# A change to a kernel

A Trainium2 kernel in raw Bass. Each change is traced through the code before it is run; then its result is given, and at the end why.

## The inputs

The reference program's inputs, by name, type and shape:

~~~text
x: float32 [64, 64, 256]
ctx_2048: float32 [64, 64, 256]
L0_xattn_q_w: float32 [256, 2048]
L0_xattn_q_b: float32 [2048]
L0_xattn_k_w: float32 [256, 2048]
L0_xattn_k_b: float32 [2048]
L0_xattn_v_w: float32 [256, 2048]
L0_xattn_v_b: float32 [2048]
L0_xattn_ki_w: float32 [256, 2048]
L0_xattn_ki_b: float32 [2048]
L0_xattn_vi_w: float32 [256, 2048]
L0_xattn_vi_b: float32 [2048]
L0_xattn_o_w: float32 [2048, 256]
L0_xattn_o_b: float32 [256]
L0_xattn_nq_s: float32 [2048]
L0_xattn_nkt_s: float32 [2048]
L0_xattn_nki_s: float32 [2048]
L0_ffn_ln_w: float32 [256]
L0_ffn_ln_b: float32 [256]
L0_ffn_W1: float32 [1024, 256]
L0_ffn_b1: float32 [1024]
L0_ffn_W2: float32 [256, 1024]
L0_ffn_b2: float32 [256]
~~~

## The kernel

This version passes the check below. Parts that the changes do not touch are left out, as marked.

~~~python
from contextlib import ExitStack
import concourse.bass as bass
from concourse import mybir
F32 = mybir.dt.float32
F16 = mybir.dt.float16
BF16 = mybir.dt.bfloat16
I32 = mybir.dt.int32
ALU = mybir.AluOpType
ACT = mybir.ActivationFunctionType
AX_X = mybir.AxisListType.X
P = 128
SEQ = 64
DIM = 256
KC = DIM // P
HEADS = 16
HEAD = 128
INNER = HEADS * HEAD
FF = 4 * DIM
FC = FF // P
TILE = 512
BLOCKS = TILE // P
QUAD = 4
GROUP = 32
# ... lines 24 to 29 left out
class Item:
    def __init__(self, value, first=None, last=None):
        self.value = value
        self.first = value if first is None else first
        self.last = self.first if last is None else last
    def __add__(self, k):
        return Item(self.value + k, self.first + k, self.last + k)
    def exists(self, total):
        inside = 0 <= self.first < total
        assert inside == (0 <= self.last < total), "a loop's turns have the same pieces of work"
        return inside
def passes(high_a, low_a, high_b, low_b):
    return ((high_a, high_b), (high_a, low_b), (low_a, high_b))
def build(nc, x, ctx_in, q_w, q_b, ki_w, ki_b, vi_w, vi_b, o_w, o_b, nq_s, nki_s,
# ... lines 44 to 48 left out
    n_blocks = tokens // P
# ... lines 50 to 54 left out
    with ExitStack() as keep:
        def sb(name, shape, dt, stack=keep):
            return stack.enter_context(nc.sbuf_tensor(name, shape, dt))
        def sem(name, stack=keep):
            return stack.enter_context(nc.semaphore(name))
# ... lines 60 to 67 left out
        gram_row = sb("gram_row", [P, 2 * DIM], F32)
        gram_const = sb("gram_const", [P, 2], F32)
        vecs = sb("vecs", [P, 5 * HEADS], F32)
        out_bias = sb("out_bias", [P, DIM], F32)
        b1_row = sb("b1_row", [P, FF], F32)
        b2_row = sb("b2_row", [P, DIM], F32)
        lnw_row = sb("lnw_row", [P, DIM], F32)
        lnb_row = sb("lnb_row", [P, DIM], F32)
        ident = sb("ident", [P, P], F32)
        ident_b = sb("ident_b", [P, P], BF16)
        ident_h = sb("ident_h", [P, P], F16)
        same_batch = sb("same_batch", [P, P], F32)
        spread = sb("spread", [P, 2, P], F32)
        diag_of = sb("diag_of", [P, SEQ], F32)
        minus_half = sb("minus_half", [P, 2], F32)
        bank = [keep.enter_context(nc.psum_tensor(f"bank{i}", [P, 512], F32)) for i in range(8)]
# ... lines 84 to 95 left out
def setup(nc, k):
    bank = k["bank"]
    ident, ident_b, vecs = k["ident"], k["ident_b"], k["vecs"]
    with ExitStack() as ctx:
        def sb(name, shape, dt):
            return ctx.enter_context(nc.sbuf_tensor(name, shape, dt))
        def sem(name):
            return ctx.enter_context(nc.semaphore(name))
        names = ["k", "q", "v", "o"]
        raw = {n: sb(f"raw_{n}", [P, KC * INNER], F32) for n in names}
# ... lines 106 to 108 left out
        w2_raw = sb("w2_raw", [P, KC * FF], F32)
        amax, expo, add, top = (sb(n, [P, FC * DIM // GROUP], F32) for n in ("amax", "expo", "add", "top"))
        nq_row = sb("nq_row", [P, INNER], F32)
        nk_row = sb("nk_row", [P, INNER], F32)
        vec_rows = sb("vec_rows", [5 * HEADS, HEAD], F32)
        wT = sb("wT", [P, HEADS, DIM + 1], F32)
        ob_row = sb("ob_row", [P, DIM], F32)
        corner = sb("corner", [P, P], F32)
        cols = sb("cols", [P, KC], F32)
        diag = sb("diag", [P, DIM], F32)
        squares = sb("squares", [P, 2 * HEADS], F32)
        square_sum = sb("square_sum", [P, 2], F32)
        ones = sb("ones", [P, P], F32)
        w_q = nk_row[:].bitcast(BF16)
        w1_q, w2_q = w_q[:, 0:FC * DIM], w_q[:, FC * DIM:2 * FC * DIM]
        loaded = {n: sem(f"loaded_{n}") for n in names}
        w1_loaded, w2_loaded = sem("w1_loaded"), sem("w2_loaded")
        vec_loaded, rows_loaded, norms_loaded = sem("vec_loaded"), sem("rows_loaded"), sem("norms_loaded")
        masks, ones_set = sem("masks"), sem("ones_set")
        vecs_mm, vecs_ready, bias_column = sem("vecs_mm"), sem("vecs_ready"), sem("bias_column")
        squared = sem("squared")
# ... lines 130 to 132 left out
        const_mm, obias_mm, obias_out = sem("const_mm"), sem("obias_mm"), sem("obias_out")
        column_out, diag_out, row_mm, row_out = sem("column_out"), sem("diag_out"), sem("row_mm"), sem("row_out")
        split_hi, split_lo = sem("split_hi"), sem("split_lo")
        scaled = sem("scaled")
        quant = sem("quant")
        ff_turned, ff_out = sem("ff_turned"), sem("ff_out")
        sources = {"k": "ki_w", "q": "q_w", "v": "vi_w", "o": "o_w"}
        n_turns = HEADS // 2
# ... lines 141 to 148 stand in the diff
                def load(n):
                    width = INNER if n != "o" else DIM
# ... lines 151 to 156 stand in the diff
                load("v")
# ... lines 158 to 173 stand in the diff
                    for t in range(1, n_turns, 2):
                        act.wait_ge(turned, order * n_turns + t + 1)
                        act.activation(wT[:, 2 * t:2 * t + 2, 0:DIM], bank[t % 2][:].rearrange("p (h n) -> p h n", h=2),
                                       ACT.Identity).then_inc(turned_odd, 1)
                def gram_high(order, g):
                    act.wait_ge(corner_mm, order + 1)
                    for c in range(KC):
                        act.activation(k["gram_h"][:, g, c, :], gram_banks[order][c][:, 0:DIM],
                                       ACT.Identity).then_inc(gram_hi, 1)
                turned_evacuation(0)
# ... lines 184 to 191 stand in the diff
                high_parts("k")
                gram_high(1, 0)
                for t in range(4):
                    act.wait_ge(ff_turned, t + 1)
                    src = bank[t % 2][:].bitcast(BF16)
                    dst = k["w1T"][:, t, :] if t < 2 else k["w2T"][:, 4 * (t - 2):4 * (t - 1), :].rearrange("p k n -> p (k n)")
                    act.activation(dst, src, ACT.Identity).then_inc(ff_out, 1)
            @block.gpsimd
            def _(pool):
                for t in (k["minus_half"], ident, k["same_batch"]):
                    pool.memset(t[:], -0.5 if t is k["minus_half"] else 0.0).then_inc(ones_set, 1)
                pool.memset(k["spread"][:], 0.0).then_inc(ones_set, 1)
                pool.memset(k["diag_of"][:], 0.0).then_inc(ones_set, 1)
                pool.memset(ones[:], 1.0).then_inc(ones_set, 1)
# ... lines 206 to 209 left out
                pool.tensor_copy(ident_b[:], ident[:]).then_inc(masks, 1)
                pool.tensor_copy(k["ident_h"][:], ident[:]).then_inc(masks, 1)
                for b in range(2):
                    rows = slice(b * SEQ, (b + 1) * SEQ)
                    pool.wait_ge(masks, 3 + 4 * b)
                    pool.memset(k["same_batch"][rows, rows], 1.0).then_inc(masks, 1)
                    pool.tensor_copy(k["diag_of"][rows, :], ident[rows, rows]).then_inc(masks, 1)
                    pool.tensor_copy(k["spread"][rows, b, 0:SEQ], ident[rows, rows]).then_inc(masks, 1)
                    pool.tensor_copy(k["spread"][rows, b, SEQ:P], ident[rows, rows]).then_inc(masks, 1)
                pool.wait_ge(masks, 11)
# ... lines 220 to 235 stand in the diff
                        dve.tensor_copy(wT[:, 2 * t:2 * t + 2, 0:DIM],
                                        bank[t % 2][:].rearrange("p (h n) -> p h n", h=2)).then_inc(turned_even, 1)
                def to_diagonal(i, sources, factor):
                    if i >= 1:
                        dve.wait_ge(row_mm, i)
                    for c, src in enumerate(sources):
                        dve.tensor_copy(cols[:, c:c + 1], src).then_inc(column_out, 1)
                    dve.wait_ge(column_out, KC * (i + 1))
# ... lines 244 to 254 stand in the diff
                                          ALU.subtract).then_inc(gram_lo, 1)
# ... lines 256 to 262 stand in the diff
                    dve.tensor_reduce(amax[:], grouped(w[:]), AX_X, ALU.max, apply_absolute_value=True).then_inc(quant, 1)
                    quantise_constants(dve, quant, base + 1, amax[:], expo[:], add[:], top[:])
                    dve.wait_ge(quant, base + 4)
                    dve.tensor_tensor(grouped(w[:]), grouped(w[:]), per_group(add[:]), ALU.add).then_inc(quant, 1)
                    dve.wait_ge(quant, base + 5)
                    dve.tensor_tensor(grouped(w[:]), grouped(w[:]), per_group(add[:]), ALU.subtract).then_inc(quant, 1)
# ... lines 269 to 296 stand in the diff
            def _(pe):
                def row_from_diagonal(i):
# ... lines 299 to 312 stand in the diff
                        if done >= 1:
                            pe.wait_ge(turned_even if t % 2 == 0 else turned_odd, done)
                        for h in range(2):
                            for c in range(KC):
                                mm = pe.transpose(bank[t % 2][:, (2 * h + c) * P:(2 * h + c + 1) * P],
# ... lines 318 to 323 stand in the diff
                    for c in range(KC):
                        for h in range(HEADS):
# ... lines 326 to 343 stand in the diff
                    pe.wait_ge(quant, QSTEPS * (t // 2 + 1))
                    dst = bank[t % 2][:].bitcast(BF16)
                    for i in range(8):
                        if t < 2:
                            src = w1_q[:, i * DIM + t * P:i * DIM + (t + 1) * P]
                        else:
                            kk, a = 4 * (t - 2) + i // 2, i % 2
                            src = w2_q[:, a * FF + kk * P:a * FF + (kk + 1) * P]
                        mm = pe.transpose(dst[:, i * P:(i + 1) * P], src, ident_b[:])
                    mm.then_inc(ff_turned, 1)
def main(nc, k):
    (wq_h, wq_l, wk_h, wk_l, wv_h, wv_l, wo_h, wo_l) = (k[n] for n in (
        "wq_h", "wq_l", "wk_h", "wk_l", "wv_h", "wv_l", "wo_h", "wo_l"))
    w1T, w2T, gram_h, gram_l, gram_row, gram_const = (k[n] for n in (
        "w1T", "w2T", "gram_h", "gram_l", "gram_row", "gram_const"))
    vecs, out_bias, b1_row, b2_row, lnw_row, lnb_row = (k[n] for n in (
        "vecs", "out_bias", "b1_row", "b2_row", "lnw_row", "lnb_row"))
    ident, ident_b, ident_h, same_batch, spread, diag_of, minus_half = (k[n] for n in (
        "ident", "ident_b", "ident_h", "same_batch", "spread", "diag_of", "minus_half"))
    x_rows, c_rows, out_rows = k["x_rows"], k["c_rows"], k["out_rows"]
    n_blocks, n_heads, n_pairs, n_tiles = k["n_blocks"], k["n_heads"], k["n_pairs"], k["n_tiles"]
    bank_s, bank_t, bank_prep, bank_ff = k["bank"][4:]
    with ExitStack() as ctx:
        def sb(name, shape, dt):
            return ctx.enter_context(nc.sbuf_tensor(name, shape, dt))
        def sem(name):
# ... lines 370 to 375 stand in the diff
        c_in = sb("c_in", [P, 2, DIM], F32)
        xn = sb("xn", [P, 2, DIM], F32)
        ln_stats, ln_mv, ln_rstd = sb("ln_stats", [P, 6], F32), sb("ln_mv", [P, 2], F32), sb("ln_rstd", [P, 1], F32)
        waiter = sb("waiter", [P, 1], F32)
        gy = sb("gy", [P, 2 * DIM], F32)
        ssq, ms, rms = sb("ssq", [P, 2], F32), sb("ms", [P, 2], F32), sb("rms", [P, 2], F32)
        rk_diag, f_block = sb("rk_diag", [P, SEQ], F32), sb("f_block", [P, SEQ], F32)
        factors = sb("factors", [P, 2 * TILE], F32)
        q_h, q_l = sb("q_h", [P, 2, 8, P], F16), sb("q_l", [P, 2, 8, P], F16)
# ... lines 385 to 391 left out
        p_T = sb("p_T", [P, 2, 2, 2, BLOCKS, 2, SEQ], F16)
# ... lines 393 to 411 left out
        zeroed = sem("zeroed")
        x_moved, c_moved = sem("x_moved"), sem("c_moved")
# ... lines 414 to 419 left out
        xc_mm, gy_mm, fb_mm, fs_mm = (sem(n) for n in ("xc_mm", "gy_mm", "fb_mm", "fs_mm"))
        xc_hi, xc_lo = sem("xc_hi"), sem("xc_lo")
        ln_step, ln_pow, xn_done = sem("ln_step"), sem("ln_pow"), sem("xn_done")
        xres = sem("xres")
        gy_step, rms_pow, diag_done, fb_done, fs_done = (sem(n) for n in ("gy_step", "rms_pow", "diag_done", "fb_done", "fs_done"))
# ... lines 425 to 430 left out
        LN_STEPS, GY_STEPS, FA_STEPS, FA2_STEPS, FQ_STEPS, GQ_STEPS, OUT_STEPS = 3, 5, 3, 3, 4, 4, 2
        def at_tile(turn, per, k):
            return Item(turn.value * per + k, turn.first * per + k, turn.last * per + k)
        def block_of(turn, u, ahead):
            u += ahead
            return at_tile(turn, BLOCKS, u), turn + u // BLOCKS, u % BLOCKS
# ... lines 437 to 440 left out
        def need(eng, semaphore, item, total, per=1, step=None):
            if item.exists(total):
                eng.wait_ge(semaphore, item.value * per + (per if step is None else step))
        def half_count(b, u):
            return b.value * 8 + (16 - 8 * u)
        def prob_halves(parity_, i):
            rows = slice(i * SEQ, (i + 1) * SEQ)
            src = bank_t[rows, :].bitcast(F16).rearrange("p (m q) -> p m q", q=SEQ)
# ... lines 449 to 451 left out
        def move(eng, copy, dst, src, turn, chunk0, done):
            if turn.exists(n_tiles):
                need(eng, xc_lo, at_tile(turn, BLOCKS, BLOCKS - 1), n_blocks)
                copy(dst[:, :, chunk0:chunk0 + KC, :], src[:, :, chunk0:chunk0 + KC, :]).then_inc(done, 1)
        def turns(eng, body):
            for lo, hi in ((0, 1), (1, 2), (2, 3), (3, n_tiles - 2), (n_tiles - 2, n_tiles - 1), (n_tiles - 1, n_tiles)):
                if hi - lo == 1:
                    body(Item(lo))
                else:
                    with eng.Fori(lo, hi) as i:
                        body(Item(i, lo, hi - 1))
            for t in range(n_tiles, n_tiles + 2):
                body(Item(t))
        with nc.Block() as block:
            @block.sync
            def _(sp):
                def load(b, turn, u):
                    if not b.exists(n_blocks):
                        return
                    need(sp, gy_step, b + -2, n_blocks, GY_STEPS, 3)
                    need(sp, y_done, b + -RING, n_blocks)
                    rows = bass.ds(b.value * P, P)
                    sp.dma_start(ring(turn, u), x_rows[rows, :]).then_inc(x_in[u % 2], 16)
                    sp.dma_start(c_in[:, u % 2, :], c_rows[rows, :]).then_inc(c_arr[u % 2], 16)
                for b in range(6):
                    load(*block_of(Item(0), 0, b))
                def body(turn):
                    for u in range(BLOCKS):
                        load(*block_of(turn, u, 6))
                        b, _, v = block_of(turn, u, -8)
                        if b.exists(n_blocks):
                            need(sp, y_done, b, n_blocks)
                            sp.dma_start(out_rows[bass.ds(b.value * P, P), :], y_out[:, v % 2, :]).then_inc(stored[v % 2], 16)
                turns(sp, body)
                for u in range(2):
                    sp.wait_ge(stored[u], 16 * (n_blocks // 2))
            @block.tensor
            def _(pe):
                def project(dst, w_h, w_l, j, chunk0):
                    for c in range(KC):
                        cols = slice(c * INNER + j * HEAD, c * INNER + (j + 1) * HEAD)
                        for i, (w, t) in enumerate(passes(w_h, w_l, xc_h, xc_l)):
                            mm = pe.matmul(dst[:], w[:, cols], tile_chunk(t, chunk0 + c),
# ... lines 495 to 533 left out
                def head_values(n, pair, quad_end, bank_a, u, s):
# ... lines 535 to 539 left out
                    for b in range(BLOCKS):
                        for i, (v, p) in enumerate(passes(v_h, v_l, 0, 1)):
                            mm = pe.matmul(bank_a[:, b * P:(b + 1) * P], v[:, u, b, s * HEAD:(s + 1) * HEAD],
                                           p_T[:, s // 2, p, s % 2, b, :, :], start=i == 0, stop=i == 2)
                    mm.then_inc(av_mm, 1)
                def out_block(n, quad_end, bank_o, quad, s):
# ... lines 546 to 550 left out
                    for h in range(QUAD):
                        head = QUAD * quad + h
                        for i, (a, w) in enumerate(passes(a_h, a_l, wo_h, wo_l)):
                            mm = pe.matmul(bank_o[:, 0:DIM], a[:, quad % 2, h, s * P:(s + 1) * P],
                                           w[:, head * DIM:(head + 1) * DIM],
                                           start=h == 0 and i == 0, stop=h == QUAD - 1 and i == 2)
                    mm.then_inc(o_mm, 1)
                def turn_probs(pair):
# ... lines 559 to 561 left out
                    need(pe, p_out, pair + -1, n_pairs, 2)
                    turned = bank_t[:].bitcast(F16).rearrange("p (i h b q) -> p i h b q", i=2, h=2, b=BLOCKS)
                    for i, part in enumerate((probs_h, probs_l)):
# ... lines 565 to 598 stand in the diff
                    if b.exists(n_blocks):
                        need(pe, fq_done, b, n_blocks)
                        need(pe, up_done, b + -1, n_blocks, 2)
                        need(pe, out_step, b + -2, n_blocks, OUT_STEPS, 1)
                        dst = bank_ff[:].bitcast(BF16)
                        for c in range(KC):
                            mm = pe.transpose(dst[:, c * P:(c + 1) * P], h_q[:, c * P:(c + 1) * P], ident_b[:])
                        mm.then_inc(ft1_mm, 1)
                def ff_up(b, half):
                    if b.exists(n_blocks):
# ... lines 609 to 611 left out
                        for c in range(KC):
                            mm = pe.matmul(bank_ff[:], h_T[:, c * P:(c + 1) * P], w1T[:, c, half * 512:(half + 1) * 512],
                                           start=c == 0, stop=c == KC - 1)
                        mm.then_inc(fl1_mm, 1)
                def ff_turn_mid(b):
                    if b.exists(n_blocks):
# ... lines 618 to 620 left out
                        dst = bank_ff[:].bitcast(BF16)
                        for c in range(FC):
                            mm = pe.transpose(dst[:, c * P:(c + 1) * P], g_q[:, c * P:(c + 1) * P], ident_b[:])
# ... lines 624 to 631 left out
                def body(turn):
                    for j in range(HEADS):
# ... lines 634 to 650 left out
                        if s == 1:
                            gram_block(ahead, u)
                            ff_up(fresh + -1, 1)
                        if s == 2:
                            ff_turn_mid(fresh + -2)
                        if s == 3:
                            key_factors(ahead)
# ... lines 658 to 671 stand in the diff
                def turned_out(j, i):
                    dst, src = prob_halves(((j - 3) // 2) % 2, i)
                    act.activation(dst, src, ACT.Identity).then_inc(p_out, 1)
                def body(turn):
                    for j in range(HEADS):
                        u, s = j // QUAD, j % QUAD
                        n = at_tile(turn, HEADS, j)
                        fresh = block_of(turn, u, -6)[0]
                        if n.exists(n_heads):
                            need(act, q_mm, n, n_heads)
                            half = slice((j % 2) * SEQ, (j % 2 + 1) * SEQ)
                            act.activation(q_h[:, j % 2, :, half], product_bank(j, "q")[:].rearrange("p (b t) -> p b t", t=SEQ),
                                           ACT.Identity, bias=vecs[:, j:j + 1]).then_inc(q_hi, 1)
# ... lines 685 to 703 left out
                        if s == 0 and b.exists(n_blocks):
                            need(act, ft1_mm, b, n_blocks)
                            act.activation(h_T[:], bank_ff[:].bitcast(BF16)[:, 0:DIM], ACT.Identity).then_inc(hT_done, 1)
# ... lines 707 to 716 left out
                        if s == 0:
                            inputs_high(turn, block_of(turn, u, 4)[0], u)
                        b = fresh + -2
                        if s == 2 and b.exists(n_blocks):
                            need(act, ft2_mm, b, n_blocks)
                            act.activation(g_T[:], bank_ff[:].bitcast(BF16), ACT.Identity).then_inc(gT_done, 1)
                        pair = at_tile(turn, 8, (j - 3) // 2)
# ... lines 724 to 740 stand in the diff
                def by_batch(ap):
                    return ap[:].rearrange("p (b t) -> p b t", t=SEQ)
                def over_keys(ap):
                    return ap[:].unsqueeze(2).to_broadcast([P, 8, SEQ])
                def inverse_root(dst, src, cols):
                    return pool.tensor_tensor(dst, src, minus_half[:, 0:cols], ALU.pow)
                def ln_power(b):
                    if b.exists(n_blocks):
                        need(pool, ln_step, b, n_blocks, LN_STEPS)
                        inverse_root(ln_rstd[:], ln_mv[:, 1:2], 1).then_inc(ln_pow, 1)
                def rms_power(b):
                    if b.exists(n_blocks):
                        need(pool, gy_step, b, n_blocks, GY_STEPS)
                        inverse_root(rms[:], ms[:], 2).then_inc(rms_pow, 1)
                def norm_rows(dst, centred, src, mv, rstd, b, step):
                    pool.tensor_tensor(centred, src, mv[:, 0:1].to_broadcast([P, DIM]), ALU.subtract).then_inc(step, 1)
                    need(pool, step, b, n_blocks)
                    return pool.tensor_tensor(dst, centred, rstd[:].to_broadcast([P, DIM]), ALU.mult)
                def block_norm(b, block_turn, u):
                    if b.exists(n_blocks):
                        need(pool, ln_pow, b, n_blocks)
                        need(pool, gy_step, b + -2, n_blocks, GY_STEPS, 3)
                        norm_rows(xn[:, u % 2, :], xn[:, u % 2, :], ring(block_turn, u), ln_mv, ln_rstd, b, xn_step).then_inc(xn_done, 1)
                        need(pool, xn_done, b, n_blocks)
                        x_b = ring(block_turn, u)
                        pool.tensor_tensor(x_b, x_b, out_bias[:], ALU.add).then_inc(xres, 1)
                def inner_norm(b, u):
# ... lines 768 to 770 left out
                    pool.tensor_tensor(ln_out[:], ln_out[:], lnw_row[:], ALU.mult).then_inc(h_step, 1)
                    need(pool, h_step, b, n_blocks, 2)
                    pool.tensor_tensor(h_in[:], ln_out[:], lnb_row[:], ALU.add).then_inc(h_done, 1)
                def round_groups(tmp, src, add, b, step):
                    pool.tensor_tensor(grouped(tmp[:]), grouped(src[:]), per_group(add[:]), ALU.add).then_inc(step, 1)
                    need(pool, step, b, n_blocks, 2, 1)
                    pool.tensor_tensor(grouped(tmp[:]), grouped(tmp[:]), per_group(add[:]), ALU.subtract).then_inc(step, 1)
                def body(turn):
                    for j in range(HEADS):
# ... lines 780 to 799 left out
                        if s == 0 and b.exists(n_blocks):
# ... lines 801 to 803 left out
                            _, block_turn, place = block_of(turn, u, -6)
# ... lines 805 to 820 left out
                        if s == 3:
                            block_norm(*block_of(turn, u, 5))
                            b, block_turn, _ = block_of(turn, u, -8)
                            if b.exists(n_blocks):
                                need(pool, out_step, b, n_blocks, OUT_STEPS)
                                before = b + -2
# ... lines 827 to 842 stand in the diff
                def low(dst, src, high, done):
                    dve.tensor_tensor(dst, src, high, ALU.subtract).then_inc(done, 1)
                def ln_block(b, block_turn, u):
                    if b.exists(n_blocks):
                        dve.wait_ge(x_in[u % 2], half_count(b, u % 2))
                        dve.bn_stats(ln_stats[:], ring(block_turn, u)).then_inc(ln_step, 1)
                        need(dve, ln_step, b, n_blocks, LN_STEPS, 1)
                        dve.memset(waiter[:], 0.0)
# ... lines 851 to 865 stand in the diff
                            dve.tensor_tensor_reduce(half, half, src[:, u % 2, :], 1.0, 0.0, ALU.mult, ALU.add,
                                                     ssq[:, i:i + 1]).then_inc(gy_step, 1)
                        need(dve, gy_step, b, n_blocks, GY_STEPS, 3)
                        need(dve, rms_pow, b + -1, n_blocks)
                        dve.scalar_tensor_tensor(ms[:], ssq[:], 1.0 / INNER, gram_const[:], ALU.mult,
                                                 ALU.add).then_inc(gy_step, 1)
                        need(dve, gy_step, b, n_blocks, GY_STEPS, 4)
                        dve.tensor_scalar(ms[:], ms[:], RMS_EPS, None, ALU.max).then_inc(gy_step, 1)
                def key_diagonal(b):
# ... lines 875 to 890 stand in the diff
                        need(dve, o_added, last, n_heads)
                        dve.bn_stats(f_stats[:], ring(block_turn, u)).then_inc(fa_step, 1)
                        need(dve, fa_step, b, n_blocks, FA_STEPS, 1)
# ... lines 894 to 896 left out
                        dve.tensor_scalar(f_mv[:, 1:2], f_mv[:, 1:2], LN_EPS, None, ALU.add).then_inc(fa_step, 1)
                def ff_inner_stats(b, block_turn, u):
                    if b.exists(n_blocks):
                        need(dve, xb_done, b, n_blocks)
                        dst = xb_block(u)
                        dve.bn_stats(g_stats[:], dst).then_inc(fa2_step, 1)
# ... lines 903 to 906 left out
                        dve.tensor_scalar(g_mv[:, 1:2], g_mv[:, 1:2], LN_EPS, None, ALU.add).then_inc(fa2_step, 1)
# ... lines 908 to 941 left out
                def body(turn):
                    for j in range(HEADS):
# ... lines 944 to 988 left out
                        if (n + -8).exists(n_heads):
# ... lines 990 to 993 left out
                            dve.tensor_tensor(x_b, product_bank(j, "o")[:, 0:DIM], x_b, ALU.add).then_inc(o_added, 1)
# ... lines 995 to 998 left out
                        if s == 1:
                            ff_inner_stats(*fresh)
                            square_sums(ahead, u)
                            ff_up_out(fresh[0] + -1, 1)
                            ff_quantised(fresh[0] + -2, gq_pool, g_tmp, g_top, g_q, gq_done)
                            ln_block(*block_of(turn, u, 5))
                        if s == 2:
                            key_diagonal(ahead)
                        if s == 3:
# ... lines 1008 to 1027 stand in the diff
        'L0_ffn_ln_b', 'L0_ffn_W1', 'L0_ffn_b1', 'L0_ffn_W2', 'L0_ffn_b2']
def kernel(**inputs):
    import numpy as _np
    import concourse.bacc as _bacc
# ... lines 1032 to 1044 left out
~~~

## The check

Each version is built for the chip and then run in the instruction-level simulator with its race detector on. The run must end, and the outputs must be finite and agree with the reference within bounds. A version can fail by a data race, a semaphore race, a deadlock, NaN or inf, wrong values, a read of memory that it has not written, or a refusal by the build. The simulator fills memory that was never written with NaN and refuses most reads of bytes that still belong to an earlier tile.

## Change 1, to the kernel above

~~~diff
--- before.py
+++ after.py
@@ -141,8 +141,6 @@
         QSTEPS = 7
         GRAMS = (("k", 1), ("q", 0))
         gram_banks = ((bank[2], bank[3]), (bank[4], bank[5]))
-        row_banks = (bank[6], bank[6], bank[7])
-        row_at = (0, DIM, DIM)
         with nc.Block() as block:
             @block.sync
             def _(sp):
@@ -151,6 +149,11 @@
                     sp.dma_start(raw[n][:].rearrange("p (c n) -> p c n", n=width),
                                  k[sources[n]].rearrange("(c p) n -> p c n", p=P)).then_inc(loaded[n], 16)
                 load("k")
+                for i, name in enumerate(("q_b", "ki_b", "nq_s", "nki_s", "vi_b")):
+                    sp.dma_start(vec_rows[i * HEADS:(i + 1) * HEADS, :],
+                                 k[name].rearrange("(h d) -> h d", d=HEAD)).then_inc(vec_loaded, 16)
+                for row, name in ((nq_row, "nq_s"), (nk_row, "nki_s")):
+                    sp.dma_start(row[:], k[name].unsqueeze(0).to_broadcast([P, INNER])).then_inc(norms_loaded, 16)
                 sp.dma_start(w1_raw[:].rearrange("p (a n) -> p a n", n=DIM),
                              k["W1"].rearrange("(a p) n -> p a n", p=P)).then_inc(w1_loaded, 16)
                 load("q")
@@ -158,16 +161,11 @@
                 sp.dma_start(w2_raw[:].rearrange("p (a n) -> p a n", n=FF),
                              k["W2"].rearrange("(a p) n -> p a n", p=P)).then_inc(w2_loaded, 16)
                 load("o")
+                for row, name in ((ob_row, "o_b"), (k["b1_row"], "b1"), (k["b2_row"], "b2"),
+                                  (k["lnw_row"], "ln_w"), (k["lnb_row"], "ln_b")):
+                    sp.dma_start(row[:], k[name].unsqueeze(0).to_broadcast([P, row.shape[1]])).then_inc(rows_loaded, 16)
             @block.scalar
             def _(act):
-                for i, name in enumerate(("q_b", "ki_b", "nq_s", "nki_s", "vi_b")):
-                    act.dma_start(vec_rows[i * HEADS:(i + 1) * HEADS, :],
-                                  k[name].rearrange("(h d) -> h d", d=HEAD)).then_inc(vec_loaded, 16)
-                for row, name in ((nq_row, "nq_s"), (nk_row, "nki_s")):
-                    act.dma_start(row[:], k[name].unsqueeze(0).to_broadcast([P, INNER])).then_inc(norms_loaded, 16)
-                for row, name in ((ob_row, "o_b"), (k["b1_row"], "b1"), (k["b2_row"], "b2"),
-                                  (k["lnw_row"], "ln_w"), (k["lnb_row"], "ln_b")):
-                    act.dma_start(row[:], k[name].unsqueeze(0).to_broadcast([P, row.shape[1]])).then_inc(rows_loaded, 16)
                 def high_parts(n):
                     act.activation(highs[n][:], raw[n][:], ACT.Identity).then_inc(split_hi, 1)
                 def turned_evacuation(order):
@@ -184,8 +182,8 @@
                 for n in ("q", "v"):
                     act.wait_ge(loaded[n], 16)
                     high_parts(n)
+                turned_evacuation(1)
                 gram_high(0, 1)
-                turned_evacuation(1)
                 act.wait_ge(loaded["o"], 16)
                 high_parts("o")
                 act.wait_ge(scaled, 3)
@@ -220,16 +218,8 @@
                 for i, n in enumerate(("q", "v", "o", "k")):
                     pool.wait_ge(split_hi, i + 1)
                     pool.tensor_tensor(lows[n][:], raw[n][:], highs[n][:], ALU.subtract).then_inc(split_lo, 1)
-                pool.wait_ge(split_lo, 4)
             @block.vector
             def _(dve):
-                dve.wait_ge(vecs_mm, 1)
-                dve.tensor_copy(vecs[:], bank[7][:, 0:5 * HEADS]).then_inc(vecs_ready, 1)
-                dve.wait_ge(vecs_ready, 1)
-                dve.tensor_tensor(squares[:], vecs[:, 0:2 * HEADS], vecs[:, 0:2 * HEADS], ALU.mult).then_inc(squared, 1)
-                dve.wait_ge(squared, 1)
-                dve.tensor_reduce(square_sum[:], squares[:].rearrange("p (g h) -> p g h", g=2), AX_X, ALU.add).then_inc(squared, 1)
-                dve.tensor_copy(wT[:, :, DIM], vecs[:, HEADS:2 * HEADS]).then_inc(bias_column, 1)
                 def turned_evacuation(order):
                     for t in range(0, n_turns, 2):
                         dve.wait_ge(turned, order * n_turns + t + 1)
@@ -244,11 +234,12 @@
                     for c in range(KC):
                         dve.tensor_scalar(diag[:, c * P:(c + 1) * P], ident[:], cols[:, c:c + 1], factor,
                                           ALU.mult, ALU.mult).then_inc(diag_out, 1)
-                def gram_parts(order, g):
+                def gram_corner(order):
                     dve.wait_ge(gram_mm, order + 1)
                     first, second = gram_banks[order]
                     dve.tensor_copy(corner[:], first[:, P:DIM]).then_inc(corner_out, 1)
                     to_diagonal(order, (first[:, DIM:DIM + 1], second[:, DIM:DIM + 1]), 2.0)
+                def gram_low(order, g):
                     dve.wait_ge(gram_hi, KC * (order + 1))
                     for c in range(KC):
                         dve.tensor_tensor(k["gram_l"][:, g, c, :], gram_banks[order][c][:, 0:DIM], k["gram_h"][:, g, c, :],
@@ -256,7 +247,7 @@
                     row_to_sbuf(order, k["gram_row"][:, g * DIM:(g + 1) * DIM])
                 def row_to_sbuf(i, dst):
                     dve.wait_ge(row_mm, i + 1)
-                    dve.tensor_copy(dst, row_banks[i][:, row_at[i]:row_at[i] + DIM]).then_inc(row_out, 1)
+                    dve.tensor_copy(dst, bank[6][:, i * DIM:(i + 1) * DIM]).then_inc(row_out, 1)
                 def quantise_weights(i, w, wq, arrived):
                     base = QSTEPS * i
                     dve.wait_ge(arrived, 16)
@@ -269,28 +260,35 @@
                     dve.wait_ge(quant, base + 6)
                     dve.tensor_tensor(grouped(wq), grouped(w[:]), per_group(top[:]), ALU.min).then_inc(quant, 1)
                 turned_evacuation(0)
+                dve.wait_ge(vecs_mm, 1)
+                dve.tensor_copy(vecs[:], bank[7][:, 0:5 * HEADS]).then_inc(vecs_ready, 1)
+                dve.wait_ge(vecs_ready, 1)
+                dve.tensor_tensor(squares[:], vecs[:, 0:2 * HEADS], vecs[:, 0:2 * HEADS], ALU.mult).then_inc(squared, 1)
+                dve.wait_ge(squared, 1)
+                dve.tensor_reduce(square_sum[:], squares[:].rearrange("p (g h) -> p g h", g=2), AX_X, ALU.add).then_inc(squared, 1)
+                dve.tensor_copy(wT[:, :, DIM], vecs[:, HEADS:2 * HEADS]).then_inc(bias_column, 1)
                 dve.wait_ge(norms_loaded, 32)
                 dve.tensor_tensor(nq_row[:], nq_row[:], nk_row[:], ALU.mult).then_inc(scaled, 1)
                 dve.wait_ge(scaled, 1)
                 quantise_weights(0, w1_raw, w1_q, w1_loaded)
-                gram_parts(0, 1)
+                gram_corner(0)
                 dve.tensor_copy(wT[:, :, DIM], vecs[:, 0:HEADS]).then_inc(bias_column, 1)
                 turned_evacuation(1)
                 dve.wait_ge(const_mm, 1)
                 dve.tensor_scalar(k["gram_const"][:], bank[7][:, 96:98], 1.0 / INNER, RMS_EPS, ALU.mult,
                                   ALU.add).then_inc(vecs_ready, 1)
+                gram_low(0, 1)
                 for c in range(KC):
                     part = raw["k"][:, c * INNER:(c + 1) * INNER]
                     dve.tensor_tensor(part, part, nq_row[:], ALU.mult).then_inc(scaled, 1)
-                gram_parts(1, 0)
                 hs = lambda i: vecs[:, i * HEADS:(i + 1) * HEADS]
                 dve.tensor_tensor(hs(2), hs(2), hs(3), ALU.mult).then_inc(vecs_ready, 1)
                 dve.wait_ge(vecs_ready, 3)
                 dve.tensor_tensor(hs(1), hs(1), hs(2), ALU.mult).then_inc(vecs_ready, 1)
+                quantise_weights(1, w2_raw, w2_q, w2_loaded)
+                gram_corner(1)
+                gram_low(1, 0)
                 dve.wait_ge(obias_mm, 1)
-                to_diagonal(2, (bank[7][:, 100:101], bank[7][:, 101:102]), 1.0)
-                quantise_weights(1, w2_raw, w2_q, w2_loaded)
-                dve.wait_ge(row_mm, 3)
                 dve.wait_ge(rows_loaded, 80)
                 dve.tensor_tensor(k["out_bias"][:], bank[7][:, DIM:2 * DIM], ob_row[:], ALU.add).then_inc(obias_out, 1)
             @block.tensor
@@ -299,14 +297,10 @@
                     pe.wait_ge(diag_out, KC * (i + 1))
                     if i == 1:
                         pe.wait_ge(row_out, 1)
-                    pe.matmul(row_banks[i][:, row_at[i]:row_at[i] + DIM], ones[:], diag[:], start=True,
+                    pe.matmul(bank[6][:, i * DIM:(i + 1) * DIM], ones[:], diag[:], start=True,
                               stop=True).then_inc(row_mm, 1)
                 pe.wait_ge(masks, 11)
-                pe.wait_ge(vec_loaded, 80)
-                pe.transpose(bank[7][:, 0:5 * HEADS], vec_rows[:], ident[0:5 * HEADS, 0:5 * HEADS]).then_inc(vecs_mm, 1)
-                pe.wait_ge(squared, 2)
-                pe.matmul(bank[7][:, 96:98], ones[:], square_sum[:], start=True, stop=True).then_inc(const_mm, 1)
-                for order, (n, g) in enumerate(GRAMS):
+                def turn_weight(order, n):
                     pe.wait_ge(loaded[n], 16)
                     for t in range(n_turns):
                         done = order * (n_turns // 2) + t // 2
@@ -318,6 +312,7 @@
                                                   raw[n][:, c * INNER + (2 * t + h) * HEAD:c * INNER + (2 * t + h + 1) * HEAD],
                                                   ident[:])
                         mm.then_inc(turned, 1)
+                def gram(order):
                     pe.wait_ge(turned_even, (order + 1) * n_turns // 2)
                     pe.wait_ge(turned_odd, (order + 1) * n_turns // 2)
                     pe.wait_ge(bias_column, order + 1)
@@ -326,18 +321,27 @@
                             mm = pe.matmul(gram_banks[order][c][:, c * P:DIM + 1], wT[:, h, c * P:(c + 1) * P],
                                            wT[:, h, c * P:DIM + 1], start=h == 0, stop=h == HEADS - 1)
                     mm.then_inc(gram_mm, 1)
+                def gram_corner(order):
                     pe.wait_ge(corner_out, order + 1)
                     pe.wait_ge(column_out, KC * (order + 1))
                     pe.transpose(gram_banks[order][1][:, 0:P], corner[:], ident[:]).then_inc(corner_mm, 1)
                     row_from_diagonal(order)
+                turn_weight(0, "k")
+                pe.wait_ge(vec_loaded, 80)
+                pe.transpose(bank[7][:, 0:5 * HEADS], vec_rows[:], ident[0:5 * HEADS, 0:5 * HEADS]).then_inc(vecs_mm, 1)
+                gram(0)
+                pe.wait_ge(squared, 2)
+                pe.matmul(bank[7][:, 96:98], ones[:], square_sum[:], start=True, stop=True).then_inc(const_mm, 1)
+                turn_weight(1, "q")
+                gram_corner(0)
+                gram(1)
                 pe.wait_ge(loaded["o"], 16)
                 pe.wait_ge(vecs_ready, 2)
-                for c in range(KC):
-                    for h in range(HEADS):
-                        mm = pe.matmul(bank[7][:, 100 + c:101 + c], raw["o"][:, h * DIM + c * P:h * DIM + (c + 1) * P],
-                                       vecs[:, 4 * HEADS + h:4 * HEADS + h + 1], start=h == 0, stop=h == HEADS - 1)
+                for h in range(HEADS):
+                    mm = pe.matmul(bank[7][:, DIM:2 * DIM], vecs[:, 4 * HEADS + h:4 * HEADS + h + 1].to_broadcast([P, P]),
+                                   raw["o"][:, h * DIM:(h + 1) * DIM], start=h == 0, stop=h == HEADS - 1)
                 mm.then_inc(obias_mm, 1)
-                row_from_diagonal(2)
+                gram_corner(1)
                 for t in range(4):
                     if t >= 2:
                         pe.wait_ge(ff_out, t - 1)
@@ -370,6 +374,8 @@
             return ctx.enter_context(nc.semaphore(name))
         def product_bank(j, product):
             return k["bank"][(j + "qvkao".index(product)) % 4]
+        def first_bank(u):
+            return (bank_s, bank_t, bank_ff, bank_prep)[u]
         xc_h, xc_l = sb("xc_h", [P, BLOCKS, 2 * KC, P], F16), sb("xc_l", [P, BLOCKS, 2 * KC, P], F16)
         next_h, next_l = sb("next_h", [P, BLOCKS, 2 * KC, P], F16), sb("next_l", [P, BLOCKS, 2 * KC, P], F16)
         x_ring = sb("x_ring", [P, RING * DIM], F32)
@@ -565,34 +571,34 @@
                         for b in range(BLOCKS):
                             mm = pe.transpose(turned[:, i, :, b, :], part[:, b * P:(b + 1) * P], ident_h[:])
                     mm.then_inc(t_mm, 1)
-                def turn_inputs(b, u):
+                def turn_inputs(b, u, bank_p=bank_prep):
                     if not b.exists(n_blocks):
                         return
                     need(pe, xn_done, b, n_blocks)
                     pe.wait_ge(c_arr[u % 2], half_count(b, u % 2))
                     need(pe, fs_done, b + -1, n_blocks)
                     for i, src in enumerate((xn, xn, c_in, c_in)):
-                        mm = pe.transpose(bank_prep[:, i * P:(i + 1) * P], src[:, u % 2, (i % 2) * P:(i % 2 + 1) * P], ident[:])
+                        mm = pe.transpose(bank_p[:, i * P:(i + 1) * P], src[:, u % 2, (i % 2) * P:(i % 2 + 1) * P], ident[:])
                     mm.then_inc(xc_mm, 1)
-                def gram_block(b, u):
+                def gram_block(b, u, bank_p=bank_prep):
                     if not b.exists(n_blocks):
                         return
                     need(pe, xc_lo, b, n_blocks)
                     for g in range(2):
                         for c in range(KC):
                             for i, (t, m) in enumerate(passes(next_h, next_l, gram_h, gram_l)):
-                                mm = pe.matmul(bank_prep[:, g * DIM:(g + 1) * DIM], t[:, u, 2 * g + c, :], m[:, g, c, :],
+                                mm = pe.matmul(bank_p[:, g * DIM:(g + 1) * DIM], t[:, u, 2 * g + c, :], m[:, g, c, :],
                                                start=c == 0 and i == 0, stop=c == KC - 1 and i == 2)
                     mm.then_inc(gy_mm, 1)
-                def key_factors(b):
+                def key_factors(b, bank_p=bank_prep):
                     if b.exists(n_blocks):
                         need(pe, diag_done, b, n_blocks)
-                        pe.matmul(bank_prep[:, 0:SEQ], same_batch[:], rk_diag[:], start=True, stop=True).then_inc(fb_mm, 1)
-                def spread_factors(b):
+                        pe.matmul(bank_p[:, 0:SEQ], same_batch[:], rk_diag[:], start=True, stop=True).then_inc(fb_mm, 1)
+                def spread_factors(b, bank_p=bank_prep):
                     if b.exists(n_blocks):
                         need(pe, fb_done, b, n_blocks)
                         for i in range(2):
-                            mm = pe.matmul(bank_prep[:, i * SEQ:(i + 1) * SEQ], spread[:, i, :], f_block[:],
+                            mm = pe.matmul(bank_p[:, i * SEQ:(i + 1) * SEQ], spread[:, i, :], f_block[:],
                                            start=True, stop=True)
                         mm.then_inc(fs_mm, 1)
                 def ff_turn_in(b):
@@ -658,14 +664,15 @@
                             ff_down(fresh + -2)
                         if j % 2 == 1:
                             turn_probs(at_tile(turn, 8, (j - 3) // 2))
-                pe.wait_ge(zeroed, 3)
-                for u in range(BLOCKS):
-                    b = Item(u)
-                    turn_inputs(b, u)
-                    gram_block(b, u)
-                    key_factors(b)
-                    if u < BLOCKS - 1:
-                        spread_factors(b)
+                for t in range(BLOCKS + 2):
+                    if t < BLOCKS:
+                        turn_inputs(Item(t), t, first_bank(t))
+                    if t >= 2:
+                        key_factors(Item(t - 2), first_bank(t - 2))
+                    if 1 <= t <= BLOCKS:
+                        gram_block(Item(t - 1), t - 1, first_bank(t - 1))
+                    if 2 <= t < BLOCKS + 1:
+                        spread_factors(Item(t - 2), first_bank(t - 2))
                 turns(pe, body)
             @block.scalar
             def _(act):
@@ -724,17 +731,17 @@
                         if j % 2 == 1 and pair.exists(n_pairs):
                             need(act, t_mm, pair, n_pairs)
                             turned_out(j, 0)
-                def inputs_high(turn, b, u):
+                def inputs_high(turn, b, u, bank_p=bank_prep):
                     if b.exists(n_blocks):
                         need(act, xc_mm, b, n_blocks)
                         need(act, c_moved, turn, n_tiles, 2)
-                        act.activation(next_h[:, u, :, :].rearrange("p s t -> p (s t)"), bank_prep[:],
+                        act.activation(next_h[:, u, :, :].rearrange("p s t -> p (s t)"), bank_p[:],
                                        ACT.Identity).then_inc(xc_hi, 1)
-                act.wait_ge(zeroed, 3)
                 for u in range(BLOCKS):
-                    inputs_high(Item(-1), Item(u), u)
+                    inputs_high(Item(-1), Item(u), u, first_bank(u))
                 move(act, act.copy, xc_h, next_h, Item(0), 0, x_moved)
                 move(act, act.copy, xc_h, next_h, Item(0), KC, c_moved)
+                act.wait_ge(zeroed, 3)
                 turns(act, body)
             @block.gpsimd
             def _(pool):
@@ -827,16 +834,18 @@
                                 if before.exists(n_blocks):
                                     pool.wait_ge(stored[u % 2], half_count(before, u % 2))
                                 pool.tensor_tensor(y_out[:, u % 2, :], res[:], ring(block_turn, u), ALU.add).then_inc(y_done, 1)
-                for t in (q_h, q_l, p_T):
-                    pool.memset(t[:].rearrange("p a b c -> p (a b c)") if len(t.shape) == 4
-                                else t[:].rearrange("p a b c d e f -> p (a b c d e f)"), 0.0).then_inc(zeroed, 1)
+                def zero(t):
+                    axes = " ".join("abcdef"[:len(t.shape) - 1])
+                    pool.memset(t[:].rearrange(f"p {axes} -> p ({axes})"), 0.0).then_inc(zeroed, 1)
                 start = Item(0)
                 ln_power(start)
                 block_norm(*block_of(start, 0, 0))
                 for u in range(BLOCKS):
-                    rms_power(Item(u))
                     ln_power(Item(u + 1))
                     block_norm(*block_of(start, u, 1))
+                    rms_power(Item(u))
+                    if u < BLOCKS - 1:
+                        zero((q_h, q_l, p_T)[u])
                 turns(pool, body)
             @block.vector
             def _(dve):
@@ -851,15 +860,15 @@
                         dve.bn_aggr(ln_mv[:], ln_stats[:]).then_inc(ln_step, 1)
                         need(dve, ln_step, b, n_blocks, LN_STEPS, 2)
                         dve.tensor_scalar(ln_mv[:, 1:2], ln_mv[:, 1:2], LN_EPS, None, ALU.add).then_inc(ln_step, 1)
-                def inputs_low(b, u):
+                def inputs_low(b, u, bank_p=bank_prep):
                     if b.exists(n_blocks):
                         need(dve, xc_hi, b, n_blocks)
-                        low(next_l[:, u, :, :].rearrange("p s t -> p (s t)"), bank_prep[:],
+                        low(next_l[:, u, :, :].rearrange("p s t -> p (s t)"), bank_p[:],
                             next_h[:, u, :, :].rearrange("p s t -> p (s t)"), xc_lo)
-                def square_sums(b, u):
+                def square_sums(b, u, bank_p=bank_prep):
                     if b.exists(n_blocks):
                         need(dve, gy_mm, b, n_blocks)
-                        dve.tensor_tensor(gy[:], bank_prep[:], gram_row[:], ALU.add).then_inc(gy_step, 1)
+                        dve.tensor_tensor(gy[:], bank_p[:], gram_row[:], ALU.add).then_inc(gy_step, 1)
                         need(dve, gy_step, b, n_blocks, GY_STEPS, 1)
                         for i, src in enumerate((xn, c_in)):
                             half = gy[:, i * DIM:(i + 1) * DIM]
@@ -875,16 +884,16 @@
                     if b.exists(n_blocks):
                         need(dve, rms_pow, b, n_blocks)
                         dve.tensor_scalar(rk_diag[:], diag_of[:], rms[:, 1:2], None, ALU.mult).then_inc(diag_done, 1)
-                def factor_block(b):
+                def factor_block(b, bank_p=bank_prep):
                     if b.exists(n_blocks):
                         need(dve, fb_mm, b, n_blocks)
-                        dve.tensor_scalar(f_block[:], bank_prep[:, 0:SEQ], rms[:, 0:1], float(HEAD) ** -0.5,
+                        dve.tensor_scalar(f_block[:], bank_p[:, 0:SEQ], rms[:, 0:1], float(HEAD) ** -0.5,
                                           ALU.mult, ALU.mult).then_inc(fb_done, 1)
-                def factor_store(b, block_turn, u):
+                def factor_store(b, block_turn, u, bank_p=bank_prep):
                     if b.exists(n_blocks):
                         need(dve, fs_mm, b, n_blocks)
                         at = (block_turn.value % 2) * TILE + u * P
-                        dve.tensor_copy(factors[:, bass.ds(at, P)], bank_prep[:, 0:P]).then_inc(fs_done, 1)
+                        dve.tensor_copy(factors[:, bass.ds(at, P)], bank_p[:, 0:P]).then_inc(fs_done, 1)
                 def ff_stats(b, block_turn, u):
                     if b.exists(n_blocks):
                         last = at_tile(block_turn, HEADS, HEADS - QUAD + u)
@@ -1008,20 +1017,24 @@
                             factor_block(ahead)
                             ff_mid_constants(fresh[0] + -1)
                             ff_out(*block_of(turn, u, -8))
-                dve.wait_ge(zeroed, 3)
                 start = Item(0)
                 ln_block(*block_of(start, 0, 0))
-                for u in range(BLOCKS):
-                    b = Item(u)
-                    inputs_low(b, u)
-                    ln_block(*block_of(start, u, 1))
-                    square_sums(b, u)
-                    key_diagonal(b)
-                    factor_block(b)
-                    if u < BLOCKS - 1:
-                        factor_store(*block_of(start, u, 0))
-                move(dve, dve.tensor_copy, xc_l, next_l, start, 0, x_moved)
-                move(dve, dve.tensor_copy, xc_l, next_l, start, KC, c_moved)
+                for t in range(BLOCKS + 2):
+                    if t < BLOCKS:
+                        inputs_low(Item(t), t, first_bank(t))
+                        ln_block(*block_of(start, t, 1))
+                    if t == BLOCKS - 1:
+                        move(dve, dve.tensor_copy, xc_l, next_l, start, 0, x_moved)
+                        move(dve, dve.tensor_copy, xc_l, next_l, start, KC, c_moved)
+                    if t >= 2:
+                        factor_block(Item(t - 2), first_bank(t - 2))
+                    if 1 <= t <= BLOCKS:
+                        square_sums(Item(t - 1), t - 1, first_bank(t - 1))
+                    if 2 <= t < BLOCKS + 1:
+                        factor_store(*block_of(start, t - 2, 0), first_bank(t - 2))
+                    if 1 <= t <= BLOCKS:
+                        key_diagonal(Item(t - 1))
+                dve.wait_ge(zeroed, 2)
                 turns(dve, body)
 _INS = ['x', 'ctx_2048', 'L0_xattn_q_w', 'L0_xattn_q_b', 'L0_xattn_ki_w', 'L0_xattn_ki_b', 'L0_xattn_vi_w',
         'L0_xattn_vi_b', 'L0_xattn_o_w', 'L0_xattn_o_b', 'L0_xattn_nq_s', 'L0_xattn_nki_s', 'L0_ffn_ln_w',
~~~

### Trace

1. Hunks in order.
- 141: `row_banks` and `row_at` go.
- 151/158: the vec, norm and row DMAs move from the ACT queue to SP, with the same semaphores `vec_loaded`, `norms_loaded`, `rows_loaded`.
- 184: ACT runs `turned_evacuation(1)` before `gram_high(0, 1)`.
- 220: the final `pool.wait_ge(split_lo, 4)` goes; the vecs work moves later on DVE.
- 244–269: `gram_parts` splits into `gram_corner` and `gram_low`; rows go to `bank[6]`; DVE is reordered.
- 299–343: PE setup is reordered; the output-bias product becomes a broadcast stationary operand into `bank[7][:, DIM:2*DIM]`.
- 370: `first_bank(u)` names bank_s, bank_t, bank_ff, bank_prep.
- 565: PE helpers take `bank_p`.
- 658: the PE prologue becomes a software pipeline of 6 trips; its `zeroed` wait goes.
- 724: the ACT prologue uses `first_bank`, and its `zeroed` wait moves before `turns`.
- 827: the pool memsets spread over the loop.
- 851–875: DVE helpers take `bank_p`.
- 1008: the DVE prologue is pipelined and waits `zeroed` 2.

2. Setup, wT and banks 0/1. Can ACT overwrite wT while gram 0 reads it? Order-1 turns come after `gram(0)` on PE, so `turned` reaches 9 only after those matmuls; the Trainium skill's TensorE page states that MATMULs complete in program order. DVE's second bias column follows its wait `gram_mm` >= 1. Closed. The order-1 transposes wait `turned_even`/`turned_odd` >= 4 before reusing banks 0 and 1.

3. Setup cycle check. PE: k turns, vec transpose, gram 0 (needs `bias_column` 1), const (needs `squared` 2), q turns, corner 0, gram 1. DVE: k evacuation, `vecs_mm` 1, squares, bias column, w1 quantise, corner 0 (needs `gram_mm` 1), q evacuation, const, then `gram_low(0, 1)`. ACT evacuates q before waiting for `corner_mm` 1, which PE posts after the q turns. Each wait has an earlier supplier, so setup runs through.

4. Bank 7. The obias matmuls write columns 256 to 511 in the bank DVE reads at 96:98. PE waits `vecs_ready` >= 2, posted by that very DVE read. The first `start=True` clears only written bits, and no group is open there. DVE reads the result after `obias_mm` 1. The stationary is [P, P] fp32 by broadcast and the moving operand is 256 wide: output row i is sum over h and d of vec[d] * o[d, n], identical on every partition, which is the row wanted.

5. Bank 6. Row 0 uses 0:256, row 1 uses 256:512. PE row 1 waits `row_out` 1, so it does not meet DVE's read of row 0. `corner` and `diag` are rewritten after `gram_mm` 2 and `row_mm` 1. Those waits cover both buffers.

6. Removed `split_lo` wait. The last lows write is then awaited by nothing printed inside the block. `out_bias` likewise gets its last write from DVE with only `obias_out` posted, in the earlier version too, while main's pool reads it with no matching wait. How the block's end orders engines is not printed; no fault is shown by a line here.

7. Memsets. `zero(t)` builds 3 axis letters for q_h and q_l, and 6 for p_T with its 7 dims. ACT waits `zeroed` 3 before its main loop, so its q_h writes follow all three. DVE waits 2, covering q_l. A write to p_T would need `t_mm`, which in turn descends from ACT's main-loop q work, after `zeroed` 3. The exact lines are left out.

8. Now the PE prologue by hand. `for t in range(BLOCKS + 2)` has 6 trips with BLOCKS = 4.
- t=0: `turn_inputs(Item(0), 0, bank_s)`. `b + -1` is Item(-1), so no `fs_done` wait. It posts `xc_mm` 1. No other stage runs.
- t=1: `turn_inputs(Item(1), 1, bank_t)`. Inside it stands, unchanged, `need(pe, fs_done, b + -1, n_blocks)`. Item(0).exists is true, so this is `pe.wait_ge(fs_done, 0 * 1 + 1)`, a wait for `fs_done` >= 1.

Who posts the first `fs_done`? `factor_store`, after `need(dve, fs_mm, b, n_blocks)`, that is `fs_mm` >= 1 for block 0. `fs_mm` is posted by PE's `spread_factors`, first called under `if 2 <= t < BLOCKS + 1`, at t=2 on the same PE queue, behind the blocked wait.

9. Could something else raise `fs_done`? In the DVE prologue `factor_store(*block_of(start, t - 2, 0), ...)` runs first at t=2, also behind `fs_mm`. DVE's main loop starts only after that prologue.

DVE itself: at t=0 it runs `inputs_low(0)` and `ln_block(1)`; at t=1 `inputs_low(Item(1))` needs `xc_hi` 2, which needs ACT's `xc_mm` 2, which needs PE past the wait. So DVE stops there, ACT stops at block 1, and the pool stops at `rms_power(Item(0))`, which needs `gy_step` 5 from `square_sums(0)`, itself behind DVE's stop and behind `gram_block(0)` on PE at t=1. The loop is closed: PE waits on `fs_done`, whose producer needs a PE instruction later in the same stream.

10. Was the old order free of it? Formerly PE ran turn, gram, key, spread for block u before `turn_inputs(u+1)`, and DVE stored block u in trip u, so `fs_done` u+1 was reachable. The wait protected bank_prep when all blocks shared it. The new banks per block remove that need, but the wait stays, with no bank condition.

11. Rest of the pipeline, briefly. `rms` is read by `factor_block(t-2)` before `square_sums(t-1)` releases the pool's overwrite; `rk_diag` is rewritten after `fb_mm`; block 3 uses bank_prep, matching the main loop's default for its spread. None of these is reached past trip 1.

12. Weighing. Setup shows no race or illegal operand in printed lines; step 6 rests on something unseen. The PE wait at trip 1 is certain on every schedule and independent of data. The forecast is a deadlock in main's prologue: PE at `fs_done` >= 1, with ACT, DVE and the pool halted behind it.

Verdict before the run: it deadlocks (chance of passing: 3 in 100).

### Result

The version deadlocked.

~~~text
DeadlockException: Deadlock detected!
simulate(): machine quiescent with 57 timeline(s) still parked — deadlock:
  core 0 I-11343: parked on SemWait { wait: SyncWait { sync_type: semaphore, id: 171, ant_name: Some("xc_mm"), wait_mode: sem_ge_imm, wait_value: Some(2), wait_reg: None }, receive_overhead_ns: 8 }
  core 0 I-13214: parked on SemWait { wait: SyncWait { sync_type: semaphore, id: 181, ant_name: Some("gy_step"), wait_mode: sem_ge_imm, wait_value: Some(5), wait_reg: None }, receive_overhead_ns: 35 }
  core 0 I-15413: parked on SemWait { wait: SyncWait { sync_type: semaphore, id: 175, ant_name: Some("xc_hi"), wait_mode: sem_ge_imm, wait_value: Some(2), wait_reg: None }, receive_overhead_ns: 7 }
[cut]
~~~

## Trying a fix

Steps 8 and 9 found this fault: ACT's `xc_mm` wait for 2, DVE's `xc_hi` wait for 2 and the pool's `gy_step` wait for 5 are three of its followers. The list is cut before PE's `fs_done` wait. A repair drops that wait for the first `BLOCKS` blocks only; block 3 would close the same cycle.

~~~diff
--- before.py
+++ after.py
@@ -577,5 +577,6 @@
                     need(pe, xn_done, b, n_blocks)
                     pe.wait_ge(c_arr[u % 2], half_count(b, u % 2))
-                    need(pe, fs_done, b + -1, n_blocks)
+                    if b.first >= BLOCKS:
+                        need(pe, fs_done, b + -1, n_blocks)
                     for i, src in enumerate((xn, xn, c_in, c_in)):
                         mm = pe.transpose(bank_p[:, i * P:(i + 1) * P], src[:, u % 2, (i % 2) * P:(i % 2 + 1) * P], ident[:])
~~~

Blocks 0 to 3 each have their own bank, so no transpose meets an unread factor. Block 4 still waits for `fs_done` 4 before it reuses `bank_prep`. The last `key_factors` waits for `diag_done` 4, which DVE posts after storing block 2, so the other three banks are free for the main loop. In the trips, each wait then has an earlier supplier. The remaining risk is a race in left-out main-loop lines, or over `zeroed`, that the deadlock hid. Chance of passing: 85 in 100.

The patched version deadlocked.

~~~text
DeadlockException: Deadlock detected!
simulate(): machine quiescent with 24 timeline(s) still parked — deadlock:
  core 0 I-11342: parked on SemWait { wait: SyncWait { sync_type: semaphore, id: 171, ant_name: Some("xc_mm"), wait_mode: sem_ge_imm, wait_value: Some(3), wait_reg: None }, receive_overhead_ns: 8 }
  core 0 I-11344: parked on DeviceAcquire { device: Engine { engine: Activation, component: WAIT_STAGE }, role: OTHER, parts: DeviceParts { mask: 65535, mode: 0 } }
  core 0 I-11346: parked on DeviceAcquire { device: Engine { engine: Activation, component: WAIT_STAGE }, role: OTHER, parts: DeviceParts { mask: 65535, mode: 0 } }
  core 0 I-11348: parked on DeviceAcquire { device: Engine { engine: Activation, component: WAIT_STAGE }, role: OTHER, parts: DeviceParts { mask: 65535, mode: 0 } }
[cut]
~~~

### A second try, on top of the first

The first fault is gone: `xc_mm` reached 2, and ACT now stops at its wait for 3; another fault shows. The printed message, cut after ACT's entries, does not show the other engines. PE's `turn_inputs` of block 2 needs `xn_done` 3, so the pool needs `ln_step` 9 from `ln_block` of block 2. The change runs that in DVE's trip 1, where it waits for `x_in[0]` at `half_count` 2 * 8 + 16 = 32. SP issues that load only after `gy_step` 3, posted by `square_sums` of block 0, which the change put behind this `ln_block`. A repair can put `square_sums` of block t - 1 ahead of `ln_block` of block t + 1. Issuing x ahead of SP's wait instead could put two loads in flight on one `x_in` semaphore.

~~~diff
--- before.py
+++ after.py
@@ -1024,5 +1024,4 @@
                     if t < BLOCKS:
                         inputs_low(Item(t), t, first_bank(t))
-                        ln_block(*block_of(start, t, 1))
                     if t == BLOCKS - 1:
                         move(dve, dve.tensor_copy, xc_l, next_l, start, 0, x_moved)
@@ -1032,4 +1031,6 @@
                     if 1 <= t <= BLOCKS:
                         square_sums(Item(t - 1), t - 1, first_bank(t - 1))
+                    if t < BLOCKS:
+                        ln_block(*block_of(start, t, 1))
                     if 2 <= t < BLOCKS + 1:
                         factor_store(*block_of(start, t - 2, 0), first_bank(t - 2))
~~~

In trip t, `square_sums` of block t - 1 needs only norms through block t, whose `ln_block` ran in trip t - 1. It then releases SP's load of block t + 1 for the `ln_block` that follows. `inputs_low` still comes first and covers the pool's last read of `ln_mv`. The `ln_block` calls still cover blocks 0 to 4, so counts are unchanged. A race in left-out lines, hidden by both deadlocks, remains the main risk. Chance of passing: 86 in 100.

The patched version passed the check.

The run confirms that both cycles are gone in the simulator; the patched version was not run on a chip. The patch cures both faults. The first try's change alone still deadlocked; the second try's change was run only on top of it. It gives up `ln_block` of the next block ahead of `square_sums`. The first try's "each wait then has an earlier supplier" was false: SP's wait for `gy_step` 3 had a later one. The `fs_done` wait could also move to the main loop's call of `turn_inputs`, which is left out.

## Why change 1 failed

The rule comes from the code: an in-order stream cannot wait for something that its own later instruction must release. Before the change, PE finished `spread_factors` and DVE `factor_store` for each of blocks 0 to 2 before the next block's `turn_inputs`.

The second fault follows the same rule through a DMA queue: DVE waited for a load that SP held back for DVE's own later increment. The old order ran `square_sums` of block 0 a whole trip before `ln_block` of block 2.

A chip would hang too, since nothing supplies the increment.

The trace in hindsight. The forecast was right. Step 8 decided it, and step 9's stops match the three printed waits. Step 11 was too brief: it passed over the cycle between SP's load of block 2 and DVE's trip 1, which held the version after the PE wait alone was mended. Its remark that `rms` is read before the overwrite is released leans on DVE's order; the patched version passed with no wait added there. Step 6 rests on an unprinted block end and step 7 on left-out p_T lines. The patched version passed with both as they stood, and its pass also bears out step 3 in the simulator; it does not settle the chip's behaviour there.

To carry over. When a serial prologue becomes a software pipeline, list every wait inside the reused helpers, the DMA queue's included, and check that its supplier needs no later instruction of the waiting stream. Waits on the previous block's last stage are the first suspects.
